# A change to a kernel

A Trainium2 kernel in raw Bass. Each change is traced through the code before it is run; then its result is given, and at the end why.

## The inputs

The reference program's inputs, by name, type and shape:

~~~text
x: float32 [8, 256, 128]
ctx_1024: float32 [8, 512, 128]
mask_1x1xSxS2_ff0: float32 [1, 1, 256, 512]
L0_xattn_Wq: float32 [128, 128]
L0_xattn_Wk: float32 [128, 128]
L0_xattn_Wv: float32 [128, 128]
L0_xattn_Wo: float32 [128, 128]
L0_ffn_gate_w: float32 [16, 128]
L0_ffn_bias_e: float32 [16]
L0_ffn_up_w: float32 [16, 64, 128]
L0_ffn_down_w: float32 [16, 128, 64]
L0_ffn_shared_up: float32 [256, 128]
L0_ffn_shared_down: float32 [128, 256]
L1_xattn_W: float32 [128, 256]
L1_xattn_b: float32 [128]
L1_ffn_w_router: float32 [128, 8]
L1_ffn_w_up: float32 [7, 128, 512]
L1_ffn_w_gate: float32 [7, 128, 512]
L1_ffn_w_down: float32 [7, 512, 128]
L1_ffn_ws_up: float32 [128, 512]
L1_ffn_ws_gate: float32 [128, 512]
L1_ffn_ws_down: float32 [512, 128]
L2_xattn_Wq: float32 [128, 128]
L2_xattn_bq: float32 [128]
L2_xattn_Aq: float32 [16, 128]
L2_xattn_Bq: float32 [128, 16]
L2_xattn_Wf: float32 [256, 128]
L2_xattn_bf: float32 [256]
L2_xattn_Af: float32 [16, 128]
L2_xattn_Bf: float32 [256, 16]
L2_xattn_Wp: float32 [128, 128]
L2_xattn_bp: float32 [128]
L2_xattn_Ap: float32 [16, 128]
L2_xattn_Bp: float32 [128, 16]
L2_ffn_gate: float32 [128, 8]
L2_ffn_experts_w1: float32 [8, 128, 512]
L2_ffn_experts_w2: float32 [8, 512, 128]
L2_ffn_experts_w3: float32 [8, 128, 512]
L3_xattn_Wq: float32 [128, 128]
L3_xattn_bq: float32 [128]
L3_xattn_Wk: float32 [128, 128]
L3_xattn_bk: float32 [128]
L3_xattn_Wv: float32 [128, 128]
L3_xattn_bv: float32 [128]
L3_xattn_Wo: float32 [128, 128]
L3_xattn_bo: float32 [128]
L3_ffn_expert_sel: float32 [64, 128]
L3_ffn_keys: float32 [64, 128, 128]
L3_ffn_values: float32 [64, 128, 128]
~~~

## The kernel

This version passes the check below. Parts that the changes do not touch are left out, as marked.

~~~python
from contextlib import ExitStack
import numpy as np
import concourse.bass as bass
from concourse import mybir
F32 = mybir.dt.float32
BF16 = mybir.dt.bfloat16
F16 = mybir.dt.float16
I32 = mybir.dt.int32
U32 = mybir.dt.uint32
ACT = mybir.ActivationFunctionType
ALU = mybir.AluOpType
AX = mybir.AxisListType
ds = bass.ds
P = 128
B = 8
# ... lines 16 to 24 left out
PARTS = 3
# ... lines 26 to 30 left out
E_GATED = 8
# ... lines 32 to 35 left out
REGION = N
TABLE3 = E3 * REGION + E3 * P
ZEROS = 2048
ZERO_PIECES = 17
ROUTED_SCALE = 2.5
L0_AT = E_GATED * GATED_COLS
ZERO_AT = L0_AT + 2 * 10 * P + 16
IOTA_AT, TRI_AT, PART_AT, BEFORE_AT, FIELD_AT, CONSTS = 0, 64, 192, 193, 209, 213
class Count:
    def __init__(self, eng, sem, base=0):
        self.eng, self.sem, self.base, self.n = eng, sem, base, 0
# ... lines 47 to 49 left out
    def wait(self):
        self.eng.wait_ge(self.sem, self.base + self.n)
# ... lines 52 to 54 left out
class Core:
    def __init__(self, nc, ctx):
        self.nc, self.ctx = nc, ctx
        self.used = []
        self.norms = 0
        self.x = self.sb("x", [P, NT + TPB, P], F32)
        self.xn = self.sb("xn", [P, NT, P], F32)
        self.xnT = self.sb("xnT", [P, N], F32)
        self.wa = self.sb("wa", [P, 64 * 256], F32)
        self.wb = self.sb("wb", [P, 8 * 1536], F32)
        self.ident = self.sb("ident", [P, P], F32)
        self.ident_bf = self.sb("ident_bf", [P, P], BF16)
        self.ones = self.sb("ones", [P, P], F32)
        self.stats = self.sb("stats", [P, NT + TPB, 6], F32)
        self.mean_var = self.sb("mean_var", [P, NT, 2], F32)
        self.std = self.sb("std", [P, NT], F32)
        self.rstd = self.sb("rstd", [P, NT], F32)
        self.shift = self.sb("shift", [P, NT], F32)
        self.ctx_sum = self.sb("ctx_sum", [P, B], F32)
        self.const = self.sb("const", [P, CONSTS], F32)
        self.w0_in, self.w1_in, self.w2_in, self.w3_in = (self.sem(f"w{n}_in") for n in range(4))
        self.rows_zero = self.sem("rows_zero")
# ... lines 77 to 84 stand in the diff
        at = slice(tile, tile + 1) if isinstance(tile, int) else ds(tile, 1)
        return self.nc.vector.bn_stats(self.stats[:, at, :].rearrange("p o s -> p (o s)"), self.x[:, at, :].rearrange("p o d -> p (o d)"))
    def sb(self, name, shape, dt):
        return self.ctx.enter_context(self.nc.sbuf_tensor(name, shape, dt))
    def sem(self, name):
        return self.ctx.enter_context(self.nc.semaphore(name))
class Phase:
    def __init__(self, c, tag):
        self.c, self.tag, self.buffers, self.signals, self.sems = c, tag, ExitStack(), ExitStack(), []
    def __enter__(self):
        return self
    def sb(self, name, shape, dt):
        return self.buffers.enter_context(self.c.nc.sbuf_tensor(self.tag + name, shape, dt))
    def sem(self, name):
        s = self.signals.enter_context(self.c.nc.semaphore(self.tag + name))
        self.sems.append(s)
        return s
    def __exit__(self, *error):
        self.c.used.append(self)
        return self.buffers.__exit__(*error)
def zero_used(c, sp):
    numbers = sorted(s.num for phase in c.used for s in phase.sems)
    while numbers:
        first = last = numbers.pop(0)
        while numbers and numbers[0] == last + 1:
            last = numbers.pop(0)
        sp.sem_clear(range(first, last + 1))
# ... lines 112 to 115 left out
def need(eng, sem, n):
    if not isinstance(n, int) or n > 0:
        eng.wait_ge(sem, n)
def norm_phase(c, n):
# ... lines 120 to 122 left out
    by = {0: ("by_dve", 3), 1: ("by_dve", 3), 2: ("by_dve", 3), 3: ("by_act", 1)}
    def tiles_of(name):
        return [t for t in range(NT) if by[t % 4][0] == name]
    with nc.Block() as block:
# ... lines 127 to 144 left out
        def _(act):
# ... lines 146 to 148 left out
            for t in tiles_of("by_act"):
                nc.scalar.activation(c.xn[:, t, :], c.x[:, TPB + t, :], ACT.Identity, bias=c.shift[:, t:t + 1],
                                     scale=c.rstd[:, t:t + 1]).then_inc(c.norm["by_act"], 1)
            for q in range(QUADS):
                act.wait_ge(turned, QUADS * n + q + 1)
                nc.scalar.copy(c.xnT[:, 512 * q:512 * q + 512], c.bank[q][:, :]).then_inc(kept, 1)
        @block.tensor
        def _(pe):
            for t in range(NT):
                name, share = by[t % 4]
                pe.wait_ge(c.norm[name], share * (QUADS * n + t // 4) + (t % 4 if share == 3 else 0) + 1)
                last = nc.tensor.transpose(c.bank[t // 4][:, P * (t % 4):P * (t % 4) + P], c.xn[:, t, :], c.ident[:, :])
                if t % 4 == 3:
                    last.then_inc(turned, 1)
    release_used(c)
def background(c, layer, arg, sp, i):
    if layer == 0:
        cols, rows = L0_AT // 8, TABLE // 8
        sp.dma_start(c.wa[:, ds(cols * i, cols)], arg["f1_w"][:, ds(cols * i, cols)]).then_inc(c.w1_in, 16)
        zeros = c.wa[:, ZERO_AT:ZERO_AT + 1024].unsqueeze(1).to_broadcast([P, rows // 1024, 1024])
        sp.dma_start(c.rows_in[ds(rows * i, rows), :].rearrange("(p n r) d -> p n (r d)", p=P, r=8), zeros).then_inc(c.rows_zero, 16)
# ... lines 170 to 176 stand in the diff
def attention_phase(c, layer, arg):
    nc = c.nc
    causal = layer == 2
    keys = 2 * P if causal else CTX
    kt_n = keys // P
    NA = NB = 1 if causal else 2
    SPAN = 384 if causal else 1024
    scale = float(D) ** -0.5
    tag = f"a{layer}_"
    with Phase(c, tag) as ph:
        sb, sem = ph.sb, ph.sem
        w = sb("w", [P, 4, P], F32)
        ctxT = sb("ctxT", [P, 2, keys], F32)
        k_full = sb("k_full", [P, keys], F32)
        q_full = sb("q_full", [P, TOK], F32)
        k_part = sb("k_part", [P, PARTS, keys], BF16)
        q_part = sb("q_part", [P, PARTS, TOK], BF16)
        KS = sb("KS", [P, 2, J, keys], BF16)
# ... lines 195 to 204 left out
        k_dram = nc.dram_tensor(tag + "k_dram", [2, SLOTS, P, keys], BF16)
        q_dram = nc.dram_tensor(tag + "q_dram", [2, SLOTS, P, TOK], BF16)
# ... lines 207 to 210 left out
            E = sb("E", [P, EBUFS, SPAN], F32)
# ... lines 212 to 237 left out
        loaded, mask_in = sem("loaded"), sem("mask_in")
# ... lines 239 to 257 left out
        def reach(eng, s, n):
            if n > 0:
                eng.wait_ge(s, n)
# ... lines 261 to 265 left out
        def q_slots(b, first, n):
            return q_dram[b % 2, first:first + n].rearrange("s r k -> r s k"), q_part[:, 0:n, :]
# ... lines 268 to 275 left out
        with nc.Block() as block:
            @block.sync
            def _(sp):
                def load_ctx(b):
                    sp.dma_start(ctxT[:, b % 2, :], arg["ctxT"][:, b, 0:keys]).then_inc(ctx_in[b % 2], 16)
                def k_out(b):
                    reach(sp, parts_k, b + 1)
                    for first, n, part in ((0, 3, 0), (3, 2, 1), (5, 1, 2)):
                        sp.dma_start(k_dram[b % 2, first:first + n].rearrange("s r k -> r s k"),
                                     k_part[:, part:part + 1, :].to_broadcast([P, n, keys])).then_inc(out_k, 16)
                def q_out(b):
                    reach(sp, parts_q, b + 1)
                    for first, n in ((0, 3), (3, 2), (5, 1)):
                        sp.dma_start(*q_slots(b, first, n)).then_inc(out_q, 16)
                def parts_out(b, first=False):
                    for g in range(2):
                        reach(sp, stack[b % 2][g], 64 * (b // 2))
                    if first:
# ... lines 294 to 313 left out
                if causal:
                    load_ctx(0)
                    sp.dma_start(w[:, :, :], arg["a2_w"]).then_inc(loaded, 16)
                    sp.dma_start(lora_a[:, :, :], arg["a2_lora_a"]).then_inc(loaded, 16)
                    sp.dma_start(lora_b[:, :, :], arg["a2_lora_b"]).then_inc(loaded, 16)
                    sp.dma_start(bias_qk[:, :], arg["a2_bias_qk"]).then_inc(loaded, 16)
                    sp.dma_start(bias_row[:, :, :], arg["a2_bias_row"]).then_inc(loaded, 16)
                    sp.dma_start(bias_v[:, :], arg["a2_bias_v"]).then_inc(loaded, 16)
                    load_ctx(1)
                else:
                    xs = arg["x"].rearrange("b (t p) d -> p (b t) d", p=P)
                    sp.dma_start(c.x[:, TPB:TPB + 4, :], xs[:, 0:4, :]).then_inc(x_in[0], 16)
                    sp.dma_start(w[:, :, :], arg["a0_w"]).then_inc(loaded, 16)
# ... lines 327 to 338 left out
                parts_out(1, first=True)
# ... lines 340 to 346 left out
                for i in range(B):
# ... lines 348 to 360 left out
                    background(c, layer, arg, sp, i)
# ... lines 362 to 463 left out
            def _(dve):
# ... lines 465 to 472 left out
                def normalise_x(tiles, n):
                    first, last = tiles[0], tiles[-1] + 1
# ... lines 475 to 477 left out
                    rstd = c.rstd[:, first:last]
                    nc.vector.tensor_scalar(rstd, c.mean_var[:, first:last, 1], EPS, None, ALU.add).then_inc(var, 1)
                    dve.wait_ge(std, n + 1)
                    nc.vector.reciprocal(rstd, c.std[:, first:last]).then_inc(var, 1)
# ... lines 482 to 583 left out
            def _(act):
# ... lines 585 to 594 left out
                def keep_k(b):
# ... lines 596 to 598 left out
                    bias = bias_qk[:, 1:2] if causal else 0.0
                    nc.scalar.activation(k_part[:, 0, :], misc[:, 0:keys], ACT.Identity, bias=bias)
                    nc.scalar.activation(k_full[:, :], misc[:, 0:keys], ACT.Identity, bias=bias).then_inc(full_k, 1)
                def keep_q(b, bank=misc):
# ... lines 603 to 605 left out
                    bias = bias_q[:, :] if causal else 0.0
                    nc.scalar.activation(q_part[:, 0, :], bank[:, 0:TOK], ACT.Identity, bias=bias, scale=scale)
                    nc.scalar.activation(q_full[:, :], bank[:, 0:TOK], ACT.Identity, bias=bias, scale=scale).then_inc(full_q, 1)
# ... lines 609 to 633 left out
                if causal:
                    act.wait_ge(loaded, LOADS)
                    nc.scalar.mul(bias_q[:, :], bias_qk[:, 0:1], scale).then_inc(bias_scaled, 1)
                    nc.scalar.activation(bias_vv[:, :], c.ident[:, :], ACT.Identity, bias=bias_v[:, :], scale=0.0).then_inc(bias_scaled, 1)
# ... lines 638 to 644 left out
                for first, n in ((0, 3), (3, 2), (5, 1)):
                    nc.scalar.dma_start(*q_slots(0, first, n)).then_inc(out_q, 16)
# ... lines 647 to 685 left out
            def _(pe):
# ... lines 687 to 736 left out
                def weigh_v(b, g, k):
# ... lines 738 to 743 left out
                    for m in range(4):
                        h = 4 * g + m
                        first = P * k if causal else 0
                        at = 2 * P * k if causal else TOK * k
                        last = nc.tensor.matmul(o_bank[G % 2][32 * m:32 * m + PVC, first:TOK], V[:, b % 2, k, h, :],
                                                E[:, h % EBUFS, at:at + TOK - first], start=(k == 0), stop=(k == kt_n - 1))
# ... lines 750 to 860 left out
                pe.wait_ge(loaded, LOADS)
# ... lines 862 to 880 left out
                project_q(1, b_bank[1])
                if causal:
                    pe.wait_ge(bias_scaled, 2)
                else:
                    pe.wait_ge(moved, 2)
                pe.wait_ge(full_q, 1)
                pe.wait_ge(setup, SETUP)
                if causal:
                    program(False)
                else:
                    masked = pe.value_load(any_mask_i[0:1, 0:1], min_val=0, max_val=1)
                    with pe.If(masked > 0):
                        program(True)
                    with pe.Else():
                        program(False)
        release_used(c)
CHUNK = 512
NC = N // CHUNK
# ... lines 899 to 909 stand in the diff
    order = list(range(weighted, tiles)) + list(range(weighted))
    RB = 3 if gate else 12
    r = ph.sb("relu", [P, RB, CHUNK], F32)
    prod = ph.sb("prod", [P, 2, CHUNK], F32)
    hT = hidden[:, 0:2 * tiles * CHUNK].rearrange("p (b i t) -> p b i t", b=2, i=tiles)
    up_bank, side_bank, down_bank = c.bank[0:2], c.bank[2:4], c.bank[4:6]
    sides = tiles if gate else weighted
    up_done, side_done, act_done, prod_done, h_done = (ph.sem(n) for n in ("up_done", "side_done", "act_done", "prod_done", "h_done"))
    down_done, x_done = ph.sem("down_done"), ph.sem("x_done")
    if gate:
        h_done = prod_done
    DOWN_AT = 1 if gate else 4
    X_AT = 3 if gate else 7
    def side_number(q, k):
        if gate:
            return tiles * q + k
        return None if order[k] >= weighted else weighted * q + k - (tiles - weighted)
    with nc.Block() as block:
        @block.sync
        def _(sp):
            router.loads(sp)
        @block.tensor
        def _(pe):
            def up_product(q, k):
                n, i = tiles * q + k, order[k]
                need(pe, act_done if not gate else prod_done, n - 1)
                rhs = c.xnT[:, CHUNK * (first + q):CHUNK * (first + q + 1)]
                nc.tensor.matmul(up_bank[n % 2][:, :], up[i], rhs, start=True, stop=True).then_inc(up_done, 1)
            def side_product(q, k):
# ... lines 939 to 941 left out
                rhs = c.xnT[:, CHUNK * (first + q):CHUNK * (first + q + 1)]
# ... lines 943 to 945 left out
                else:
                    lhsT, rows = router.scale_rows(i, q)
# ... lines 948 to 956 left out
            router.pe(pe)
            for q in range(chunks):
                if q == 0 and not gate:
                    for k in range(tiles):
                        up_product(q, k)
                    router.pe_weights(pe)
                for k in range(tiles):
                    if q or gate:
                        up_product(q, k)
                    side_product(q, k)
                    if k == DOWN_AT and q:
                        down_product(q - 1)
            down_product(chunks - 1)
        @block.scalar
        def _(act):
            router.act(act)
            for q in range(chunks):
                for k in range(tiles):
                    n = tiles * q + k
                    if gate:
                        act.wait_ge(side_done, n + 1)
                        need(act, h_done, n + 1 - RB)
                        nc.scalar.activation(r[:, n % RB, :], side_bank[n % 2][:, :], ACT.Silu).then_inc(act_done, 1)
                    else:
# ... lines 981 to 987 stand in the diff
        def _(dve):
            def add_to_x(q):
                dve.wait_ge(down_done, q + 1)
                xs = c.x[:, TPB + TPC * (first + q):TPB + TPC * (first + q + 1), :]
                nc.vector.tensor_tensor(xs, xs, down_bank[q % 2][:, :].rearrange("p (t d) -> p t d", t=TPC), ALU.add).then_inc(x_done, 1)
                if not gate:
                    dve.wait_ge(x_done, q + 1)
                    for t in range(TPC):
                        c.take_stats(TPB + TPC * (first + q) + t)
            router.dve(dve)
            for q in range(chunks):
                for k in range(tiles):
                    n, m = tiles * q + k, side_number(q, k)
                    if k == X_AT and q:
                        add_to_x(q - 1)
                    if m is None:
                        continue
                    dve.wait_ge(act_done, n + 1)
# ... lines 1006 to 1015 left out
            router.dve_last(dve)
        @block.gpsimd
        def _(pool):
            router.pool(pool)
            if not gate:
                for q in range(chunks):
                    for k in range(tiles):
                        n, m = tiles * q + k, side_number(q, k)
                        need(pool, down_done, q - 1)
                        if m is None:
                            pool.wait_ge(act_done, n + 1)
                            first = r[:, n % RB, :]
                        else:
                            pool.wait_ge(prod_done, m + 1)
                            first = prod[:, m % 2, :]
                        nc.gpsimd.tensor_tensor(hT[:, q % 2, order[k], :], first, r[:, n % RB, :], ALU.mult).then_inc(h_done, 1)
class Router0:
    def __init__(self, c, ph, arg):
        self.c, self.arg = c, arg
        self.w = c.wa[:, L0_AT + 2 * HID0 * P:L0_AT + 2 * HID0 * P + E0]
        sb = ph.sb
        self.bias = sb("bias", [P, E0], F32)
        self.spread_f = sb("spread_f", [PARTS * E0, 8 * P], F32)
        self.spread = sb("spread", [PARTS * E0, 8 * P], BF16)
        self.scores = sb("scores", [P, NT, E0], F32)
        self.sc = sb("sc", [P, NT, E0], F32)
        self.pair = sb("pair", [P, 6, NT * 4], F32)
        self.group = sb("group", [P, NT, 4], F32)
        self.beats = sb("beats", [P, 2, NT, 4, 4], F32)
        self.rank = sb("rank", [P, NT, 4], F32)
        self.masked = sb("masked", [P, NT, E0], F32)
        self.top = sb("top", [P, NT, 8], F32)
        self.at = sb("at", [P, NT, 8], U32)
        self.at_f = sb("at_f", [P, NT, 4], F32)
        self.hot = sb("hot", [P, NT, 4, E0], F32)
        self.weight = sb("weight", [P, NT, E0], F32)
        self.den = sb("den", [P, NT], F32)
        self.part = sb("part", [P, NT, PARTS, E0], BF16)
        self.partT = sb("partT", [PARTS * E0, N], BF16)
        self.loaded, self.logits, self.scored = ph.sem("r_loaded"), ph.sem("r_logits"), ph.sem("r_scored")
        self.step, self.ready = ph.sem("r_step"), ph.sem("r_ready")
        self.turned, self.kept, self.copied = ph.sem("r_turned"), ph.sem("r_kept"), ph.sem("r_copied")
# ... lines 1058 to 1063 stand in the diff
        for t in range(NT):
            last = nc.tensor.matmul(c.bank[7][:, E0 * t:E0 * t + E0], c.xnT[:, P * t:P * t + P], self.w, start=True, stop=True)
        last.then_inc(self.logits, 1)
    def pe_weights(self, pe):
        nc, c = self.c.nc, self.c
        pe.wait_ge(self.ready, 1)
        for t in range(NT):
            out = c.bank[6 + t // 8][:, :].bitcast(BF16)[0:PARTS * E0, P * (t % 8):P * (t % 8) + P]
            last = nc.tensor.transpose(out, self.part[:, t, :, :].rearrange("p m e -> p (m e)"), c.ident_bf[:, :])
            if t % 8 == 7:
                last.then_inc(self.turned, 1)
        pe.wait_ge(self.kept, 2)
        pe.wait_ge(self.copied, 1)
    def scale_rows(self, i, q):
        return self.spread[:, P * i:P * i + P], self.partT[:, CHUNK * q:CHUNK * q + CHUNK]
    def act(self, act):
# ... lines 1080 to 1090 stand in the diff
            act.wait_ge(self.turned, half + 1)
            nc.scalar.copy(self.partT[:, 1024 * half:1024 * half + 1024],
                           c.bank[6 + half][:, :].bitcast(BF16)[0:PARTS * E0, :]).then_inc(self.kept, 1)
    def dve_last(self, dve): pass
    def pool(self, pool):
        self.c.nc.gpsimd.memset(self.c.wb[:, 8 * 1536 - ZEROS:], 0.0).then_inc(self.c.zeros_set, 1)
        pool.wait_ge(self.loaded, 32)
        self.c.nc.gpsimd.tensor_copy(self.spread[:, :], self.spread_f[:, :]).then_inc(self.copied, 1)
    def dve(self, dve):
        nc, c = self.c.nc, self.c
        v = nc.vector
        step = Count(dve, self.step)
        dve.wait_ge(self.loaded, 32)
        dve.wait_ge(self.scored, 1)
        step.link(v.tensor_tensor(self.sc[:, :, :], self.scores[:, :, :], self.bias[:, :].unsqueeze(1).to_broadcast([P, NT, E0]), ALU.add))
        a, b, cc, d = (self.sc[:, :, :].rearrange("p t (g m) -> p (t g) m", g=4)[:, :, m] for m in range(4))
        hi1, lo1, hi2, lo2, both, rest = (self.pair[:, m, :] for m in range(6))
        step.add(v.tensor_tensor(hi1, a, b, ALU.max))
        step.add(v.tensor_tensor(lo1, a, b, ALU.min))
# ... lines 1110 to 1120 left out
        before = c.const[:, BEFORE_AT:BEFORE_AT + 16].rearrange("p (g h) -> p g h", g=4).unsqueeze(1).to_broadcast([P, NT, 4, 4])
# ... lines 1122 to 1139 left out
        weight = self.weight[:, :, :]
        step.link(v.tensor_tensor(weight, weight, self.scores[:, :, :], ALU.mult))
        step.link(v.tensor_reduce(self.den[:, :], weight, AX.X, ALU.add))
        step.link(v.tensor_scalar(self.den[:, :], self.den[:, :], 1e-20, None, ALU.add))
        step.link(v.reciprocal(self.den[:, :], self.den[:, :]))
        step.link(v.scalar_tensor_tensor(out=weight, in0=weight, scalar=ROUTED_SCALE, in1=self.den[:, :].unsqueeze(2).to_broadcast([P, NT, E0]),
                                         op0=ALU.mult, op1=ALU.mult))
        part = [self.part[:, :, m, :] for m in range(PARTS)]
        step.link(v.tensor_copy(part[0], weight))
        step.link(v.tensor_tensor(weight, weight, part[0], ALU.subtract))
        step.link(v.tensor_copy(part[1], weight))
        v.tensor_tensor(part[2], weight, part[1], ALU.subtract).then_inc(self.ready, 1)
def layer0_ffn(c, arg):
    with Phase(c, "f0_") as ph:
        router = Router0(c, ph, arg)
        up = [c.wa[:, L0_AT + P * i:L0_AT + P * i + P] for i in range(HID0)]
        down = [c.wa[:, L0_AT + P * (HID0 + i):L0_AT + P * (HID0 + i) + P] for i in range(HID0)]
        dense_block(c, ph, up, None, down, 8, router, c.wb)
# ... lines 1158 to 1182 stand in the diff
                pe.wait_ge(rows_ready, 1)
                for t in range(NT):
                    out = c.bank[t // 4][:, P * (t % 4):P * (t % 4) + P]
                    nc.tensor.matmul(out, c.xnT[:, P * t:P * t + P], w[:, 0, :], start=True, stop=False)
                    nc.tensor.matmul(out, one_hot[:, t // TPB, :], rows[:, :], start=False, stop=True).then_inc(out_done, 1)
            @block.scalar
            def _(act):
# ... lines 1190 to 1196 stand in the diff
                    dve.wait_ge(out_done, 4 * (q + 1))
                    xs = c.x[:, TPB + 4 * q:TPB + 4 * q + 4, :]
                    nc.vector.tensor_tensor(xs, xs, c.bank[q][:, :].rearrange("p (t d) -> p t d", t=4), ALU.add).then_inc(added, 1)
                    dve.wait_ge(added, q + 1)
                    for t in range(4):
                        c.take_stats(TPB + 4 * q + t)
class Beside:
    def __init__(self, c, pool, dve_last):
        self.c, self.pool, self.dve_last = c, pool, dve_last
    def pe(self, pe):
# ... lines 1207 to 1213 stand in the diff
        at = (E_GATED - 1) * GATED_COLS
        gate, up, down = ([c.wa[:, at + skip + P * i:at + skip + P * i + P] for i in range(4)] for skip in (0, HID, 2 * HID))
        dense_block(c, ph, up, gate, down, 0, Beside(c, pool, dve_last), c.wa[:, L0_AT:], first, chunks)
class Routes3:
    def __init__(self, c, ph, arg):
        self.c, self.arg, self.E, self.K, self.last = c, arg, E3, 4, E3 - 1
        sb, sem = ph.sb, ph.sem
        E, K = self.E, self.K
        self.w = sb("w_router", [P, E], F32)
        self.xT = sb("x_turned", [P, 2, TOK], F32)
        self.key = sb("key", [P, NT, E], F32)
        self.top = sb("top", [P, NT, 8], F32)
        self.at = sb("at", [P, NT, 8], U32)
        self.gate = sb("gate", [P, NT, K], F32)
        self.at_bf = sb("at_bf", [P, NT, K], BF16)
        self.iota_bf = sb("iota_bf", [P, E], BF16)
        self.hot = sb("hot", [P, NT, K, E], BF16)
        self.pair = sb("pair", [P, TPB, 2, E], BF16)
        self.chosen = sb("chosen", [P, 2, TPB, E], BF16)
        self.before = sb("before", [P, NT + 1, E], BF16)
# ... lines 1234 to 1253 left out
        self.loaded, self.step, self.const_bf = sem("r_loaded"), sem("r_step"), sem("r_const_bf")
# ... lines 1255 to 1262 left out
    def load(self, sp):
        sp.dma_start(self.w[:, :], self.arg["e3_router"]).then_inc(self.loaded, 16)
# ... lines 1265 to 1306 left out
    def pe_logits(self, pe, b):
        nc = self.c.nc
        pe.wait_ge(self.loaded, 16)
# ... lines 1310 to 1320 left out
        v, chain, at, E, K = self.c.nc.vector, self.chain, self.tiles(b), self.E, self.K
# ... lines 1322 to 1346 left out
    def pe_rank(self, pe, b):
        nc, out = self.c.nc, self.rank_bank[:, 0:TPB * self.E]
        pe.wait_ge(self.const_bf, 2)
        pe.wait_ge(self.picked, b + 1)
        need(pe, self.placed, b)
        nc.tensor.matmul(out, self.tri[:, :], self.chosen[:, b % 2, :, :].rearrange("p t e -> p (t e)"), start=True, stop=False)
        nc.tensor.matmul(out, self.ones_bf[:, :], self.before[:, TPB * b:TPB * b + TPB, :].rearrange("p t e -> p (t e)"),
                         start=False, stop=True).then_inc(self.ranked, 1)
    def dve_place(self, dve, b):
        v, chain, K = self.c.nc.vector, self.chain, self.K
        dve.wait_ge(self.ranked, b + 1)
        ranks = self.rank_bank[:, 0:TPB * self.E].rearrange("p (t e) -> p t e", t=TPB)
        v.tensor_tensor(self.place[:, :, :], ranks, self.region[:, :].unsqueeze(1).to_broadcast([P, TPB, self.E]), ALU.add).then_inc(self.placed, 1)
        dve.wait_ge(self.placed, b + 1)
        chain.link(v.tensor_tensor(self.spread[:, :, :, :], self.hot[:, self.tiles(b), :, :],
                                   self.place[:, :, :].unsqueeze(2).to_broadcast([P, TPB, K, self.E]), ALU.mult))
        at = slice(TPB * K * b, TPB * K * (b + 1))
        chain.link(v.tensor_reduce(self.pos_f[:, at].rearrange("p (t k) -> p t k", t=TPB), self.spread[:, :, :, :], AX.X, ALU.add))
        v.tensor_copy(self.pos[:, at], self.pos_f[:, at]).then_inc(self.pos_done, 1)
# ... lines 1366 to 1372 stand in the diff
                pool.indirect_dma_start(out=c.rows3[:, :], out_offset=bass.IndirectOffsetOnAxis(ap=self.pos[:, K * t + j:K * t + j + 1], axis=0),
                                        in_=c.xn[:, t, :], in_offset=None).then_inc(c.scattered, 16)
    def pe_count(self, pe):
        pe.wait_ge(self.picked, NT // TPB)
        self.c.nc.tensor.matmul(self.count_bank[:, 0:self.E], self.ones_bf[:, :], self.before[:, NT, :], start=True, stop=True).then_inc(self.counted, 1)
    def dve_table(self, dve):
        nc, c, v, chain, E, cum = self.c.nc, self.c, self.c.nc.vector, self.chain, self.E, self.cum
        dve.wait_ge(self.counted, 1)
        chain.link(v.tensor_scalar(self.tiles_i[:, :], self.count_bank[:, 0:E], float(P - 1), None, ALU.add))
        chain.link(v.tensor_scalar(self.tiles_i[:, :], self.tiles_i[:, :], 7, None, ALU.logical_shift_right))
        chain.add(v.tensor_copy(self.tiles_f[:, :], self.tiles_i[:, :]))
        chain.link(v.tensor_copy(cum[:, 0, :], self.tiles_i[:, :]))
        now, d = 0, 1
        while d < E:
            chain.add(v.tensor_copy(cum[:, 1 - now, 0:d], cum[:, now, 0:d]))
            chain.link(v.tensor_tensor(cum[:, 1 - now, d:], cum[:, now, d:], cum[:, now, 0:E - d], ALU.add))
            now, d = 1 - now, 2 * d
        self.ends = cum[:, now, :]
        part, table = c.const[:, PART_AT:PART_AT + 1], self.table_f
        chain.link(v.tensor_scalar(cum[:, 1 - now, :], cum[:, now, :], part, None, ALU.is_le))
# ... lines 1393 to 1396 left out
        chain.link(v.tensor_tensor(table[:, 2:3], part, table[:, 2:3], ALU.subtract))
# ... lines 1398 to 1414 left out
        v, chain, K, E = self.c.nc.vector, Count(dve, self.packing), self.K, self.E
# ... lines 1416 to 1424 left out
def layer3_attention(c, arg, routes):
    nc = c.nc
    KT = CTX // P
    with Phase(c, "a3_") as ph:
        sb, sem = ph.sb, ph.sem
# ... lines 1430 to 1443 left out
        loaded, biased = sem("loaded"), sem("biased")
# ... lines 1445 to 1453 left out
        with nc.Block() as block:
            @block.sync
            def _(sp):
                sp.dma_start(w[:, :, :], arg["a3_w"]).then_inc(loaded, 16)
                sp.dma_start(bias_qk[:, :], arg["a3_bias_qk"]).then_inc(loaded, 16)
                sp.dma_start(bias_vo[:, :, :], arg["a3_bias_vo"]).then_inc(loaded, 16)
# ... lines 1460 to 1467 left out
            def _(pe):
# ... lines 1469 to 1508 left out
                pe.wait_ge(loaded, 48)
# ... lines 1510 to 1533 left out
            def _(act):
                def project(b):
                    act.wait_ge(proj_k, b + 1)
                    need(act, logits, 2 * b - 2)
                    nc.scalar.activation(kT[:, b % 2, :], k_bank[:, :], ACT.Identity, bias=bias_qk[:, 1:2]).then_inc(full_k, 1)
                    act.wait_ge(proj_q, b + 1)
                    nc.scalar.activation(qT[:, b % 2, :], q_bank[:, 0:TOK], ACT.Identity, bias=bias_q[:, :], scale=scale).then_inc(full_q, 1)
                def exps(b):
                    for t in range(TPB):
# ... lines 1543 to 1545 left out
                        nc.scalar.activation(prob[:, b % 2, t, :], l_bank[t][:, :], ACT.Exp, bias=neg_max[:, b % 2, t:t + 1],
                                             accum_out=total[:, b % 2, t:t + 1]).then_inc(exp_done, 1)
                act.wait_ge(loaded, 48)
# ... lines 1549 to 1570 left out
            def _(dve):
# ... lines 1572 to 1590 left out
                dve.wait_ge(loaded, 48)
# ... lines 1592 to 1617 left out
            def _(pool):
                pool.wait_ge(loaded, 48)
# ... lines 1620 to 1623 left out
def layer3(c, arg):
    with Phase(c, "r3_") as ph:
        routes = Routes3(c, ph, arg)
        layer3_attention(c, arg, routes)
        experts_phase(c, 3, arg, routes)
class Experts:
    def __init__(self, layer):
        self.layer = layer
        self.gated = layer != 3
        self.E = E3 if layer == 3 else E_GATED
        self.K = {1: 1, 2: 2, 3: 4}[layer]
        self.last = self.E - 2 if layer == 1 else self.E - 1
        self.before = {1: 0, 2: NT, 3: 3 * NT}[layer]
        self.cols = GATED_COLS if self.gated else 2 * P
        self.tiles = N * self.K // P + self.E
        self.per_step = 1 if self.gated else 4
        self.steps = self.tiles // self.per_step
        assert self.steps % 4 == 0 and self.tiles * P <= TABLE and self.tiles <= P
def in_slots(nc, eng, T, slot, first=2):
    for k in range(first + 4):
        slot(0, k)
    with eng.Fori(4, T - 4, 4) as s:
        s = nc.s_assert_within(s, 4, T - 8, skip_runtime_bounds_check_because="the loop goes by fours")
        for k in range(first, first + 4):
            slot(s, k)
    for k in range(first, 6):
        slot(T - 4, k)
def experts_phase(c, layer, arg, routes=None):
    nc = c.nc
    m = Experts(layer)
    E, K, T, W = m.E, m.K, m.steps, m.per_step * P
    PER_SLOT = 16 if routes is None else 32
    weights, weights_in = (c.wb, c.w2_in) if layer == 2 else (c.wa, c.w1_in if layer == 1 else c.w3_in)
# ... lines 1657 to 1663 stand in the diff
            at_f = sb("at_f", [P, NT, K], F32)
            gate = sb("gate", [P, NT, K], F32)
            small = sb("small", [P, 2, NT], F32)
            at_bf = sb("at_bf", [P, NT, K], BF16)
            iota_bf = sb("iota_bf", [P, E], BF16)
            hot = sb("hot", [P, NT, K, E], BF16)
            chosen = sb("chosen", [P, NT, E], BF16)
            sums = sb("sums", [P, 2, NT + 1, E], BF16)
            tri = sb("tri", [P, P], BF16)
            ones_bf = sb("ones_bf", [P, P], BF16)
            tiles_i = sb("tiles_i", [P, E], I32)
            cum = sb("cum", [P, 3, E], F32)
            place = sb("place", [P, NT, E], F32)
            spread = sb("spread", [P, NT, K, E], F32)
            pos_f = sb("pos_f", [P, NT * K], F32)
            pos = sb("pos", [P, NT * K], I32)
            owner_f = sb("owner_f", [P, 2], F32)
            owner_row = sb("owner_row", [1, P], F32)
            owner_mix = sb("owner_mix", [1, P], F32)
# ... lines 1683 to 1691 left out
        BACK = 16 if layer == 1 else 8
        back = sb("back", [P, BACK, P], F32)
        rows_out = nc.dram_tensor(f"rows_out{layer}", [m.tiles * P, P], F32)
        loaded, logits_done, key_done, step_done = sem("loaded"), sem("logits_done"), sem("key_done"), sem("step_done")
# ... lines 1696 to 1710 left out
        def rows_at(eng, s, k, j):
            n = 4 * s + (4 * k + j)
            at = eng.value_load(routes.first_row[0:1, ds(n, 1)] if not isinstance(n, int) else routes.first_row[0:1, n:n + 1],
                                min_val=0, max_val=TABLE3 - P)
            return c.rows3[ds(at, P), :]
# ... lines 1716 to 1724 left out
        def gather(pool):
            for k in range(4):
                pool.wait_ge(stored[k], 16 * T // 4)
            for n in range(NT * K):
                need(pool, back_used, n - BACK + 1)
                pool.indirect_dma_start(out=back[:, n % BACK, :], out_offset=None, in_=rows_out[:, :],
                                        in_offset=bass.IndirectOffsetOnAxis(ap=pos[:, n:n + 1], axis=0)).then_inc(c.back_in[n % 8], 16)
        def combine(dve):
            for n in range(NT * K):
                dve.wait_ge(c.back_in[n % 8], 16 * ((m.before + (n if BACK == 8 else NT * K - 8 + n % 8)) // 8 + 1))
                xs_t = c.x[:, TPB + n // K, :]
                if n % K:
                    dve.wait_ge(back_used, n)
                nc.vector.scalar_tensor_tensor(out=xs_t, in0=back[:, n % BACK, :], scalar=gate[:, n // K, n % K:n % K + 1], in1=xs_t,
                                               op0=ALU.mult, op1=ALU.add).then_inc(back_used, 1)
                if n % K == 0 and n and layer != 3:
                    dve.wait_ge(back_used, n)
                    c.take_stats(TPB + n // K - 1)
            if layer != 3:
                dve.wait_ge(back_used, NT * K)
                c.take_stats(TPB + NT - 1)
        def route():
# ... lines 1747 to 1753 stand in the diff
                def _(pool):
                    if layer != 1:
# ... lines 1756 to 1762 stand in the diff
                    last.then_inc(logits_done, 1)
                    pe.wait_ge(const_bf, 2)
                    pe.wait_ge(sums_done, 1)
                    half = max(1, NT * E // 512)
                    per = NT // half
                    for b in range(half):
                        out = c.bank[2 + b][:, 0:per * E]
                        nc.tensor.matmul(out, tri[:, :], chosen[:, per * b:per * b + per, :].rearrange("p t e -> p (t e)"), start=True, stop=False)
                        nc.tensor.matmul(out, ones_bf[:, :], sums[:, 0, per * b:per * b + per, :].rearrange("p t e -> p (t e)"), start=False, stop=True)
# ... lines 1772 to 1779 stand in the diff
                        nc.scalar.activation(key[:, :, :], key[:, :, :], ACT.Exp).then_inc(key_done, 1)
                    if layer == 2:
                        act.wait_ge(gate_go, 1)
                        nc.scalar.activation(gate[:, :, 1], small[:, 0, :], ACT.Exp).then_inc(key_done, 1)
                @block.vector
                def _(dve):
                    v = nc.vector
                    step = Count(dve, step_done)
                    v.tensor_copy(tri[:, :], c.const[:, TRI_AT:TRI_AT + P]).then_inc(const_bf, 1)
                    v.memset(ones_bf[:, :], 1.0).then_inc(const_bf, 1)
                    step.add(v.tensor_copy(iota_bf[:, :], c.const[:, IOTA_AT:IOTA_AT + E]))
                    step.link(v.memset(sums[:, :, 0:1, :], 0.0))
                    dve.wait_ge(logits_done, 1)
                    if layer == 1:
                        logits = c.bank[0][:, 0:NT * E].rearrange("p (t e) -> p t e", t=NT)
                        wide = [P, NT, E]
                        step.link(v.tensor_reduce(small[:, 0, :], logits, AX.X, ALU.max))
                        step.add(v.tensor_tensor(key[:, :, :], logits, small[:, 0, :].unsqueeze(2).to_broadcast(wide), ALU.subtract))
# ... lines 1798 to 1806 left out
                    if layer == 2:
# ... lines 1808 to 1816 left out
                    if layer == 1:
# ... lines 1818 to 1852 left out
                    part = NT // 4
                    for g in range(4):
                        tiles = slice(part * g, part * g + part)
                        ranks = c.bank[2 + part * g // per][:, part * g % per * E:(part * g % per + part) * E]
                        step.link(v.tensor_tensor(place[:, tiles, :], ranks.rearrange("p (t e) -> p t e", t=part),
                                                  cum[:, 2:3, :].to_broadcast([P, part, E]), ALU.add))
                        step.link(v.tensor_tensor(spread[:, tiles, :, :], hot[:, tiles, :, :],
                                                  place[:, tiles, :].unsqueeze(2).to_broadcast([P, part, K, E]), ALU.mult))
                        at_pos = slice(part * K * g, part * K * (g + 1))
                        step.link(v.tensor_reduce(pos_f[:, at_pos].rearrange("p (t k) -> p t k", t=part), spread[:, tiles, :, :], AX.X, ALU.add))
# ... lines 1863 to 1867 left out
        if layer == 1:
            layer1_shared(c, "s1_", 0, NC // 2, scatter, lambda dve: None)
        with nc.Block() as block:
            @block.sync
            def _(sp):
# ... lines 1873 to 1879 left out
                def store(s, k):
                    sp.wait_ge(y_ready, s + k + 1)
                    sp.dma_start(rows_of(rows_out, s + k), columns(y, k)).then_inc(stored[k % 4], 16)
# ... lines 1883 to 1890 left out
                in_slots(nc, sp, T, slot, first=1)
            @block.gpsimd
            def _(pool):
# ... lines 1894 to 1900 left out
                if routes is not None:
# ... lines 1902 to 1904 left out
                    in_slots(nc, pool, T, slot, first=1)
                    pool.wait_ge(routes.packing, 16)
                if layer != 1:
# ... lines 1908 to 2034 left out
            def _(dve):
# ... lines 2036 to 2060 left out
                if layer != 1:
                    combine(dve)
        if layer == 1:
# ... lines 2064 to 2082 left out
def build(nc, arg, out, phases=ALL_PHASES):
# ... lines 2084 to 2096 left out
def laid_out(inputs):
# ... lines 2098 to 2120 left out
    o["e1_router"], o["e2_router"], o["e3_router"] = a["L1_ffn_w_router"], a["L2_ffn_gate"], a["L3_ffn_expert_sel"].T
    o["a1_w"] = np.stack([a["L1_xattn_W"][:, :P].T, a["L1_xattn_W"][:, P:].T])
    o["a1_bias"] = a["L1_xattn_b"][None]
    o["one_hot8"] = np.repeat(np.eye(B, dtype=np.float32)[:, :, None], P, axis=2)
# ... lines 2125 to 2130 left out
def kernel(**inputs):
# ... lines 2132 to 2135 left out
    arg = {k: nc.dram_tensor("in_" + k, v.shape, mybir.dt.from_np(v.dtype), kind="ExternalInput").ap() for k, v in arrays.items()}
    out = nc.dram_tensor("out", (B, TOK, P), F32, kind="ExternalOutput").ap()
# ... lines 2138 to 2140 left out
~~~

## The check

Each version is built for the chip and then run in the instruction-level simulator with its race detector on. The run must end, and the outputs must be finite and agree with the reference within bounds. A version can fail by a data race, a semaphore race, a deadlock, NaN or inf, wrong values, a read of memory that it has not written, or a refusal by the build. The simulator fills memory that was never written with NaN and refuses most reads of bytes that still belong to an earlier tile.

## Change 1, to the kernel above

~~~diff
--- before.py
+++ after.py
@@ -77,8 +77,11 @@
         self.norm = {n: self.sem("norm_" + n) for n in ("stats", "var", "std", "by_dve", "by_act", "turned", "kept")}
         self.scattered, self.back_in = self.sem("scattered"), [self.sem(f"back_in{k}") for k in range(8)]
         self.rows_in = nc.dram_tensor("rows_in", [TABLE, P], F32)
-        self.rows3, self.rows3_zero = nc.dram_tensor("rows3", [TABLE3, P], F32), self.sem("rows3_zero")
+        self.rows3, self.rows3_zero = nc.dram_tensor("rows3", [TABLE3, P], F32), [self.sem(f"rows3_zero{k}") for k in range(3)]
         self.zeros_set = self.sem("zeros_set")
+        self.a1_w, self.a1_bias = self.sb("a1_w", [P, 2, P], F32), self.sb("a1_bias", [1, P], F32)
+        self.a1_one_hot, self.e1_router = self.sb("a1_one_hot", [B, B, P], F32), self.sb("e1_router", [P, E_GATED], F32)
+        self.a1_in, self.e1_in = self.sem("a1_in"), self.sem("e1_in")
         self.wiping = False
         self.bank = [ctx.enter_context(nc.psum_tensor(f"bank{i}", [P, 512], F32)) for i in range(8)]
     def take_stats(self, tile):
@@ -170,7 +173,7 @@
     else:
         if i < 2:
             cols = E_GATED * GATED_COLS // 8
-            sp.wait_ge(c.rows3_zero, 16 * ZERO_PIECES)
+            wait_for_zeros(c, sp)
             sp.dma_start(c.wb[:, cols * (6 + i):cols * (7 + i)], arg["f2_w"][:, cols * (6 + i):cols * (7 + i)]).then_inc(c.w2_in, 16)
         cols = 2 * P * E3 // 8
         sp.dma_start(c.wa[:, ds(cols * i, cols)], arg["f3_w"][:, ds(cols * i, cols)]).then_inc(c.w3_in, 16)
@@ -899,11 +902,15 @@
 TPC = CHUNK // P
 E0 = 16
 HID0 = 8 + 2
-def zero_pieces(c, act, first, last):
+def zero_pieces(c, sp, first, last):
     part = TABLE3 // ZERO_PIECES
     zeros = c.wb[:, E_GATED * GATED_COLS - ZEROS:].unsqueeze(1).to_broadcast([P, part // ZEROS, ZEROS])
     for n in range(first, last):
-        act.dma_start(c.rows3[part * n:part * n + part, :].rearrange("(p n r) d -> p n (r d)", p=P, r=ZEROS // P), zeros).then_inc(c.rows3_zero, 16)
+        need(sp, c.rows3_zero[n % 3], 16 * (n // 3))
+        sp.dma_start(c.rows3[part * n:part * n + part, :].rearrange("(p n r) d -> p n (r d)", p=P, r=ZEROS // P), zeros).then_inc(c.rows3_zero[n % 3], 16)
+def wait_for_zeros(c, eng):
+    for k in range(3):
+        eng.wait_ge(c.rows3_zero[k], 16 * len(range(k, ZERO_PIECES, 3)))
 def dense_block(c, ph, up, gate, down, weighted, router, hidden, first=0, chunks=NC):
     nc = c.nc
     tiles = len(up)
@@ -981,7 +988,6 @@
                         act.wait_ge(up_done, n + 1)
                         need(act, h_done, n + 1 - RB)
                         nc.scalar.activation(r[:, n % RB, :], up_bank[n % 2][:, :], ACT.Relu).then_inc(act_done, 1)
-                    router.act_beside(act, n)
                 if q == 0 and not gate:
                     router.act_weights(act)
         @block.vector
@@ -1058,6 +1064,13 @@
     def loads(self, sp):
         sp.dma_start(self.bias[:, :], self.arg["f0_bias"]).then_inc(self.loaded, 16)
         sp.dma_start(self.spread_f[:, :], self.arg["spread0"]).then_inc(self.loaded, 16)
+        c = self.c
+        sp.dma_start(c.a1_w[:, :, :], self.arg["a1_w"].rearrange("n p d -> p n d")).then_inc(c.a1_in, 16)
+        sp.dma_start(c.a1_bias[:, :], self.arg["a1_bias"]).then_inc(c.a1_in, 16)
+        sp.dma_start(c.a1_one_hot[:, :, :], self.arg["one_hot8"]).then_inc(c.a1_in, 16)
+        sp.dma_start(c.e1_router[:, :], self.arg["e1_router"]).then_inc(c.e1_in, 16)
+        sp.wait_ge(c.zeros_set, 1)
+        zero_pieces(c, sp, 0, 12)
     def pe(self, pe):
         nc, c = self.c.nc, self.c
         pe.wait_ge(c.w0_in, 16)
@@ -1080,11 +1093,6 @@
         nc, c = self.c.nc, self.c
         act.wait_ge(self.logits, 1)
         nc.scalar.activation(self.scores[:, :, :], c.bank[7][:, 0:NT * E0].rearrange("p (t e) -> p t e", t=NT), ACT.Sigmoid).then_inc(self.scored, 1)
-    def act_beside(self, act, n):
-        if n == 0:
-            act.wait_ge(self.c.zeros_set, 1)
-        if n % 3 == 0:
-            zero_pieces(self.c, act, n // 3, n // 3 + 1)
     def act_weights(self, act):
         nc, c = self.c.nc, self.c
         for half in range(2):
@@ -1158,25 +1166,21 @@
 def layer1_attention(c, arg):
     nc = c.nc
     with Phase(c, "a1_") as ph:
-        w = ph.sb("w", [P, 2, P], F32)
-        bias = ph.sb("bias", [1, P], F32)
-        one_hot = ph.sb("one_hot", [B, B, P], F32)
+        w, bias, one_hot = c.a1_w, c.a1_bias, c.a1_one_hot
         mean = ph.sb("mean", [P, B], F32)
         rows = ph.sb("rows", [B, P], F32)
-        loaded, mean_ready, rows_out, rows_ready = (ph.sem(n) for n in ("loaded", "mean", "rows_out", "rows_ready"))
+        mean_ready, rows_out, rows_ready = (ph.sem(n) for n in ("mean", "rows_out", "rows_ready"))
         out_done, added = ph.sem("out_done"), ph.sem("added")
         with nc.Block() as block:
             @block.sync
             def _(sp):
-                sp.dma_start(w[:, :, :], arg["a1_w"].rearrange("n p d -> p n d")).then_inc(loaded, 16)
-                sp.dma_start(bias[:, :], arg["a1_bias"]).then_inc(loaded, 16)
-                sp.dma_start(one_hot[:, :, :], arg["one_hot8"]).then_inc(loaded, 16)
+                zero_pieces(c, sp, 12, 15)
                 cols = E_GATED * GATED_COLS // 8
                 for n in range(6):
                     sp.dma_start(c.wb[:, cols * n:cols * n + cols], arg["f2_w"][:, cols * n:cols * n + cols]).then_inc(c.w2_in, 16)
             @block.tensor
             def _(pe):
-                pe.wait_ge(loaded, 48)
+                pe.wait_ge(c.a1_in, 48)
                 pe.wait_ge(mean_ready, 1)
                 nc.tensor.matmul(c.bank[7][0:B, 0:P], mean[:, :], w[:, 1, :], start=True, stop=False)
                 nc.tensor.matmul(c.bank[7][0:B, 0:P], c.ones[0:1, 0:B], bias[:, :], start=False, stop=True).then_inc(rows_out, 1)
@@ -1190,7 +1194,6 @@
                 nc.scalar.mul(mean[:, :], c.ctx_sum[:, :], 1.0 / CTX).then_inc(mean_ready, 1)
                 act.wait_ge(rows_out, 1)
                 nc.scalar.copy(rows[:, :], c.bank[7][0:B, 0:P]).then_inc(rows_ready, 1)
-                zero_pieces(c, act, 14, 16)
             @block.vector
             def _(dve):
                 for q in range(NT // 4):
@@ -1207,7 +1210,6 @@
         pe.wait_ge(self.c.w1_in, 16 * 8)
     def loads(self, sp): pass
     def act(self, act): pass
-    def act_beside(self, act, n): pass
     def dve(self, dve): pass
 def layer1_shared(c, tag, first, chunks, pool, dve_last):
     with Phase(c, tag) as ph:
@@ -1366,7 +1368,7 @@
     def pool_scatter(self, pool, b):
         c, K = self.c, self.K
         if b == 0:
-            pool.wait_ge(c.rows3_zero, 16 * ZERO_PIECES)
+            wait_for_zeros(c, pool)
         pool.wait_ge(self.pos_done, b + 1)
         for t in range(TPB * b, TPB * b + TPB):
             for j in range(K):
@@ -1657,7 +1659,7 @@
     with Phase(c, f"e{layer}_") as ph:
         sb, sem = ph.sb, ph.sem
         if routes is None:
-            w_router = sb("w_router", [P, E], F32)
+            w_router = sb("w_router", [P, E], F32) if layer != 1 else c.e1_router
             key = sb("key", [P, NT, E], F32)
             top = sb("top", [P, NT, 8], F32)
             at = sb("at", [P, NT, 8], U32)
@@ -1747,7 +1749,10 @@
             with nc.Block() as block:
                 @block.sync
                 def _(sp):
-                    sp.dma_start(w_router[:, :], arg[f"e{layer}_router"]).then_inc(loaded, 16)
+                    if layer == 1:
+                        zero_pieces(c, sp, 15, ZERO_PIECES)
+                    else:
+                        sp.dma_start(w_router[:, :], arg[f"e{layer}_router"]).then_inc(loaded, 16)
                     sp.wait_ge(owner_done, 1)
                     sp.dma_start(owner_row[:, :], owner_f[:, 1:2]).then_inc(owner_in, 16)
                 @block.gpsimd
@@ -1756,7 +1761,7 @@
                         scatter(pool)
                 @block.tensor
                 def _(pe):
-                    pe.wait_ge(loaded, 16)
+                    pe.wait_ge(c.e1_in if layer == 1 else loaded, 16)
                     for t in range(NT):
                         out = c.bank[t * E // 512][:, E * t % 512:E * t % 512 + E]
                         last = nc.tensor.matmul(out, c.xnT[:, P * t:P * t + P], w_router[:, :], start=True, stop=True)
@@ -1772,8 +1777,6 @@
                     nc.tensor.matmul(c.bank[4][:, 0:E], ones_bf[:, :], sums[:, 0, NT, :], start=True, stop=True).then_inc(counted, 1)
                 @block.scalar
                 def _(act):
-                    if layer == 1:
-                        zero_pieces(c, act, 16, ZERO_PIECES)
                     act.wait_ge(logits_done, 1)
                     if layer == 1:
                         act.wait_ge(step_done, 4)
~~~

### Trace

1. The hunks, in order.
   - Core: `rows3_zero` becomes a list of three semaphores. New persistent buffers `a1_w`, `a1_bias`, `a1_one_hot`, `e1_router` are added, with new semaphores `a1_in`, `e1_in`.
   - `background`: the wait on zeros becomes `wait_for_zeros(c, sp)`.
   - `zero_pieces`: the queue moves from scalar to sync, with a wait before each piece and an increment on `rows3_zero[n % 3]`. `wait_for_zeros` is new.
   - `dense_block`: the call to `act_beside` goes.
   - `Router0.loads`: four loads, a wait on `zeros_set`, then pieces 0 to 11.
   - `Router0.act_beside` is removed.
   - `layer1_attention`: `w`, `bias`, `one_hot` become the core buffers; pieces 12 to 14 are issued on sync; PE waits on `a1_in`; the scalar call goes.
   - `Beside.act_beside` is removed.
   - `pool_scatter`: `wait_for_zeros(c, pool)`.
   - `experts_phase`: `w_router` is `c.e1_router` in layer 1; sync issues pieces 15 and 16; PE waits on `e1_in`; the scalar call goes.

2. Coverage of the table. The pieces are `range(0, 12)`, `range(12, 15)` and `range(15, 17)`, so 0 to 16 once each, 17 in all. With NT = 16 and NC = 4, the old code issued 14 in layer 0 (n = 0, 3, ..., 39), then 14 and 15, then 16. The same table rows are covered.

3. Semaphore arithmetic. Piece 0 uses semaphore 0 with `need(..., 0)`, which emits no wait, and pieces 1 and 2 likewise. Piece 3 waits for semaphore 0 at 16, met only by all of piece 0. Piece 7 waits for semaphore 1 at 32, after pieces 1 and 4. Piece 16 waits for semaphore 1 at 80, after 1, 4, 7, 10, 13. At each wait exactly `n // 3` earlier DMAs have been issued on that semaphore, so no later DMA can fill the count. The Trainium skill (DMA: Bandwidth & Descriptors) warns that two DMAs in flight on one semaphore can satisfy an intermediate count early. Here each semaphore has one in flight, so that hazard does not arise.

4. Final totals. `len(range(0, 17, 3))` = 6, `len(range(1, 17, 3))` = 6, `len(range(2, 17, 3))` = 5, giving 96, 96 and 80. The pieces per semaphore are 0, 3, ..., 15; 1, 4, ..., 16; 2, 5, ..., 14: six, six and five. No wait asks for more than arrives. Both old users of the single semaphore, `background` and `pool_scatter`, are converted, and no printed line compares the list itself.

5. Can the zeros source be overwritten while a piece reads it? The source is `c.wb[:, E_GATED * GATED_COLS - ZEROS:]`, columns 10240 to 12287 with GATED_COLS = 1536. It is set by the memset of `c.wb[:, 8 * 1536 - ZEROS:]`, the same range, with `zeros_set` on it. In layer 0, `hT` takes 2 * 10 * 512 = 10240 columns, 0 to 10239. In layer 1, sync loads six groups of 1536, ending at 9216. Groups 6 and 7 are loaded in layer 2 after `wait_for_zeros`. The shared expert's hidden buffer is in `wa`. All the printed writers are disjoint or ordered.

6. Can sync block another engine in layer 0? Sync first queues the two loads on `loaded`, then the four new ones, then `sp.wait_ge(c.zeros_set, 1)`. Pool's first instruction in `router.pool` is the memset with that increment, and it waits for nothing. `bias` and `spread_f` are issued before the wait, so Pool's and the vector engine's `loaded` 32 arrive regardless. Sync does no other printed work in this block. No cycle forms.

7. The neighbours in layer 1. In `layer1_attention` pieces 12, 13, 14 wait for 9, 10, 11, already issued. The `f2_w` loads follow and no engine of that block waits on them. In route, pieces 15 and 16 wait for 12 and 13, then sync waits on `owner_done`. Neither earlier wait depends on route's work, so owner is only delayed. Removing scalar's calls removes the scalar wait on `zeros_set`, which guarded only its own DMA.

8. Who writes the moved operands? `a1_w`, `a1_bias`, `a1_one_hot` are loaded by three DMAs on `a1_in`, and PE waits for 48, the full total. The shapes [P, 2, P], [1, P], [B, B, P] match the old destinations. `e1_router` is [P, 8]; layer 1 has E = 8, as before, and PE waits for `e1_in` at 16. These names are core buffers with no other printed writer, and their semaphores are not in a Phase, so `zero_used` does not clear them. In layer 1 the phase's `loaded` receives nothing from this load; the PE wait is switched too.

9. Are the removed methods still called? Only `router.act_beside(act, n)` in `dense_block` called them, and it is removed. `need` and `zero_pieces` are module functions reached at run time.

10. Space. The growth is 1024 + 512 + 4096 + 32 = 5664 bytes per partition. The printed core buffers were 114688 in `wa` and `wb`, 25600 in `x`, `xn`, `xnT`, and 2916 in the rest: 143204, now 148868. The layer 0 FFN phase adds 25472 for the router and 28672 for `r` and `prod`: 203012 against about 208 KiB, so it fits. The attention phase can be larger: J, EBUFS and most of lines 195 to 237 are not printed, and Routes3 together with experts cannot be summed either. Those totals stay open; in layer 1 attention 5632 bytes leave the phase as they join the core.

11. Semaphore number: four more in the core, one fewer in the `a1_` phase. The total is not formed by the printed lines; Phase semaphores are returned after `release_used`, whose body is left out.

12. Data order on rows3. Each piece writes a disjoint range of 8192 rows, so unordered pieces do not collide. The scatter of layer 3 waits for all three totals. Descriptors: the shape of a piece is unchanged, and sync and scalar are both HWDGE, so the queue change adds no rule.

13. Weighing. Nothing printed gives a race, a short count or a cycle. The riskiest new access is piece n reusing a semaphore and reading the tail of `wb`; `need(sp, c.rows3_zero[n % 3], 16 * (n // 3))` closes the count and `wait_for_zeros` before the `f2_w` tail load closes the overwrite. The residual risk is the build refusing 5664 more persistent bytes in the attention phase. The forecast is a pass.

Verdict before the run: it passes the check (chance of passing: 79 in 100).

### Result

The version passed the check. It also gave the right result on a Trainium2 chip.

## Why change 1 passed

A near version failed with a semaphore race:

~~~text
SemaphoreRace: SP (I-9386) waits for semaphore $121 rows3_zero >= 16, which can be met by SP (I-9381) (incremented it to 16) and also by SP (I-9384) (incremented it to 64): on hardware the wait may pass after either.
~~~

From that version to this one:

~~~diff
--- before.py
+++ after.py
@@ -78,5 +78,5 @@
         self.scattered, self.back_in = self.sem("scattered"), [self.sem(f"back_in{k}") for k in range(8)]
         self.rows_in = nc.dram_tensor("rows_in", [TABLE, P], F32)
-        self.rows3, self.rows3_zero = nc.dram_tensor("rows3", [TABLE3, P], F32), self.sem("rows3_zero")
+        self.rows3, self.rows3_zero = nc.dram_tensor("rows3", [TABLE3, P], F32), [self.sem(f"rows3_zero{k}") for k in range(3)]
         self.zeros_set = self.sem("zeros_set")
         self.a1_w, self.a1_bias = self.sb("a1_w", [P, 2, P], F32), self.sb("a1_bias", [1, P], F32)
@@ -174,5 +174,5 @@
         if i < 2:
             cols = E_GATED * GATED_COLS // 8
-            sp.wait_ge(c.rows3_zero, 16 * ZERO_PIECES)
+            wait_for_zeros(c, sp)
             sp.dma_start(c.wb[:, cols * (6 + i):cols * (7 + i)], arg["f2_w"][:, cols * (6 + i):cols * (7 + i)]).then_inc(c.w2_in, 16)
         cols = 2 * P * E3 // 8
@@ -907,6 +907,9 @@
     zeros = c.wb[:, E_GATED * GATED_COLS - ZEROS:].unsqueeze(1).to_broadcast([P, part // ZEROS, ZEROS])
     for n in range(first, last):
-        need(sp, c.rows3_zero, 16 * (n - 3))
-        sp.dma_start(c.rows3[part * n:part * n + part, :].rearrange("(p n r) d -> p n (r d)", p=P, r=ZEROS // P), zeros).then_inc(c.rows3_zero, 16)
+        need(sp, c.rows3_zero[n % 3], 16 * (n // 3))
+        sp.dma_start(c.rows3[part * n:part * n + part, :].rearrange("(p n r) d -> p n (r d)", p=P, r=ZEROS // P), zeros).then_inc(c.rows3_zero[n % 3], 16)
+def wait_for_zeros(c, eng):
+    for k in range(3):
+        eng.wait_ge(c.rows3_zero[k], 16 * len(range(k, ZERO_PIECES, 3)))
 def dense_block(c, ph, up, gate, down, weighted, router, hidden, first=0, chunks=NC):
     nc = c.nc
@@ -1366,5 +1369,5 @@
         c, K = self.c, self.K
         if b == 0:
-            pool.wait_ge(c.rows3_zero, 16 * ZERO_PIECES)
+            wait_for_zeros(c, pool)
         pool.wait_ge(self.pos_done, b + 1)
         for t in range(TPB * b, TPB * b + TPB):
~~~

The place most likely to break is the new throttle in `zero_pieces`, which waits for earlier zeroing DMAs while later ones are being issued. It holds through `need(sp, c.rows3_zero[n % 3], 16 * (n // 3))`. When piece n waits, exactly n // 3 DMAs have been issued on its semaphore, so the wait asks for everything issued and no other increment can supply the count. The finals 96, 96 and 80 in `wait_for_zeros` match six, six and five pieces.

The near version kept one semaphore and `need(sp, c.rows3_zero, 16 * (n - 3))`. Its first real wait is at n = 4, for 16, with pieces 0 to 3 issued and able to bring 64. The message names exactly these values: >= 16, met by the DMA that took it to 16 or the one that took it to 64. The two are likely pieces 0 and 3.

The deciding rule is in the message: different increments with no order between them must not be able to meet one wait. The Trainium skill's DMA page gives the ground: engines finish independently, so DMAs in flight on one semaphore can fill an intermediate count.

In the kernel before the change, the printed waits on `rows3_zero` asked only for `16 * ZERO_PIECES`, the full total, so one semaphore sufficed.

The trace in hindsight. The forecast was right. Step 3 decided it: "no later DMA can fill the count", with piece 16 waiting for 80 after pieces 1, 4, 7, 10 and 13, and step 4 matched the totals.

Step 10 left the attention and Routes3 space sums open on left-out lines; the result settles that the build accepts the 5664 extra bytes. Step 11 rested on the left-out body of `release_used`; the result settles that the semaphores fit. Step 5 spoke only of the printed writers of the tail of `wb`; the race detector and the chip run found nothing there.

To carry over. When a DMA stream is throttled by waiting on its own earlier DMAs, check at each wait that the value equals everything issued so far on that semaphore, or that each increment it leaves out is ordered after the ones it counts. A wait for less than that total, without such an order, needs the in-flight DMAs split over several semaphores.
